# A change to a kernel

A Trainium2 kernel in raw Bass. Each change is traced through the code before it is run; then its result is given, and at the end why.

## The inputs

The reference program's inputs, by name, type and shape:

~~~text
x: float32 [16, 256, 128]
ctx_768: float32 [16, 64, 96]
L0_attn_Wq: float32 [128, 128]
L0_attn_bq: float32 [128]
L0_attn_Wk: float32 [128, 128]
L0_attn_bk: float32 [128]
L0_attn_Wv: float32 [128, 128]
L0_attn_bv: float32 [128]
L0_attn_Wo: float32 [128, 128]
L0_attn_bo: float32 [128]
L0_xattn_Wq: float32 [128, 128]
L0_xattn_bq: float32 [128]
L0_xattn_Wk: float32 [96, 128]
L0_xattn_bk: float32 [128]
L0_xattn_Wv: float32 [96, 128]
L0_xattn_bv: float32 [128]
L0_xattn_W1: float32 [128, 256]
L0_xattn_b1: float32 [256]
L0_xattn_W2: float32 [256, 128]
L0_xattn_b2: float32 [128]
L0_ffn_router_w: float32 [16, 128]
L0_ffn_gate_up_w: float32 [16, 128, 256]
L0_ffn_down_w: float32 [16, 128, 128]
L0_ffn_shared_gate_w: float32 [256, 128]
L0_ffn_shared_up_w: float32 [256, 128]
L0_ffn_shared_down_w: float32 [128, 256]
~~~

## The kernel

This version passes the check below. Parts that the changes do not touch are left out, as marked.

~~~python
import numpy as np
import concourse.bass as bass
from concourse import mybir
from contextlib import ExitStack
F32 = mybir.dt.float32
BF16 = mybir.dt.bfloat16
I32 = mybir.dt.int32
U32 = mybir.dt.uint32
ACT = mybir.ActivationFunctionType
ALU = mybir.AluOpType
AX = mybir.AxisListType
B, S, E = 16, 256, 128
# ... lines 13 to 18 left out
NE, TOPK, ED, SD = 16, 2, 128, 256
CAP = B * S + 128
TILES = B * S * TOPK // 128 + NE
ROWS = B * S * TOPK
SLOT = E + 16
RING = 8
# ... lines 25 to 59 left out
def at_least(eng, sem, value):
    if not isinstance(value, int) or value > 0:
        eng.wait_ge(sem, value)
def decoder(nc, t, out, phases="ABC"):
    ctx = ExitStack()
    with ctx:
# ... lines 66 to 78 left out
        e_ = Sems("expert_")
        h_ = Sems("shared_")
        g_ = Sems("gather_")
        X = sb("x_rows", [128, NT, E])
        constants = sb("constants", list(t["constants"].shape))
        held, at = {}, 0
# ... lines 85 to 87 left out
        ident, same_head, outside, head_of_row = (held[n] for n in ("ident", "same_head", "outside", "head_of_row"))
# ... lines 89 to 105 left out
        x3T = sb("x3T", [128, B * S])
        wgu = sb("wgu", [E, NE, 2 * ED])
        ck32 = x3T[:, 0:2 * B * M].rearrange("p (b a k) -> p b a k", a=2, k=M)
        ckres = x3T[:, 2 * B * M:4 * B * M].rearrange("p (b a k) -> p b a k", a=2, k=M)
        ckpart = wgu[:, 0:12, :].rearrange("p e h -> p (e h)").bitcast(BF16).rearrange("p (i b a k) -> p i b a k", i=3, a=2, k=M)
# ... lines 111 to 147 left out
        shT = sb("shT", [128, 6, 128])
        wd = kbd[0][:, :, :, :, :].rearrange("p j n a k -> p (j n a k)").bitcast(F32).rearrange("p (e c) -> p e c", c=E)
# ... lines 150 to 170 left out
        tile_of = sb("tile_of", [128, 4])
        tails = sb("tails", [1, NE], I32)
        tile_row = sb("tile_row", [1, 2, 128], I32)
        gate = sb("gate", [128, NT * TOPK])
        xt = [sb(f"xt{i}", [128, SLOT]) for i in range(RING)]
        xtT = [sb(f"xtT{i}", [E, 128]) for i in range(2)]
        sg = [sb(f"sg{i}", [128, ED]) for i in range(2)]
        eh = [sb(f"eh{i}", [128, ED]) for i in range(2)]
        ehT = [sb(f"ehT{i}", [ED, 128]) for i in range(2)]
        ey = [sb(f"ey{i}", [128, E]) for i in range(4)]
        sgs = probs[:, 0:4, :].rearrange("p (c i) n -> p c (i n)", c=2)
        shs = probs[:, 4:8, :].rearrange("p (c i) n -> p c (i n)", c=2)
        ring_space = [qs[0][:, :, :].rearrange("p j q -> p (j q)"), qs[1][:, :, :].rearrange("p j q -> p (j q)"),
                      kbd[1][:, :, :, :, :].rearrange("p j n a k -> p (j n a k)")]
        yrow = [ring_space[min(i // 2, 2)][:, 1024 * (i - 2 * min(i // 2, 2)):1024 * (i - 2 * min(i // 2, 2)) + 1024].bitcast(F32)
                .rearrange("p (k c) -> p k c", c=E) for i in range(RING)]
        CV_BANKS = (2, 3, 6, 7)
# ... lines 188 to 193 stand in the diff
        def loop2(eng, body, n):
            for k in (0, 1):
                body(k, 0, k)
            with eng.Fori(1, n // 2 - 1) as i:
                for k in (0, 1):
# ... lines 199 to 205 stand in the diff
                    if not isinstance(k, int) or 0 <= k - lag < n:
# ... lines 207 to 225 stand in the diff
            with eng.Fori(alone // 2, B // 2 - 1) as i:
                body(2 * i, 0, True, True)
                body(2 * i + 1, 1, True, True)
            body(B - 2, 0, True, False)
            body(B - 1, 1, False, False)
        def numbers(eng, where, most):
            return nc.values_load_multi_w_load_instructions(where, engines=[eng.engine], min_val=0, max_val=most,
                                                            skip_runtime_bounds_check_because="the plan keeps them in range")[1]
        CROSS = "B" in phases
        def routed(b):
            return "C" in phases and (not isinstance(b, int) or 0 <= b < B)
        def wait_apart(eng, *waits):
            held = [(sem, v if isinstance(v, int) else eng.to_reg(v)) for sem, v in waits]
            eng.wait_ge(w_("began"), 1)
            for sem, v in held:
                at_least(eng, sem, v)
# ... lines 242 to 244 left out
        def _(sp):
            def load(dst, src, sem="weights", **how):
                sp.dma_start(dst, src, **how).then_inc(w_(sem), 16)
# ... lines 248 to 276 left out
            def regroup(s, b, p, keys):
                at = 0 if keys else S * p
                at_least(sp, s("pair"), 4 * (b - 1))
                for k in range(3):
                    sp.wait_ge(s("part"), 3 * b + k + 1)
                    for i in range(NP):
                        if Q_PART[i] == k:
                            sp.dma_start(qs[p][16 * i:16 * i + 16, :, :], part[:, k, at:at + S]).then_inc(s("got"), 16)
                        if keys and K_PART[i] == k:
                            sp.dma_start(kbd[p][16 * i:16 * i + 16].rearrange("r j n a k -> r j (n a k)"),
                                         part[:, k, S:3 * S]).then_inc(s("got"), 16)
                    if k == 0 and not keys:
                        sp.dma_start(ckbd[p][0:KROWS, :, :, :].rearrange("r j a k -> r j (a k)"),
                                     ck_scr[:, :, :, bass.ds(2 * M * b, 2 * M)].rearrange("i r j n -> (i r) j n")).then_inc(s("got"), 16)
                        at_least(sp, s("od"), b - 1)
                        sp.dma_start(cvbd[p][:, :, :], cvbd_all[:, bass.ds(b, 1), :, :].squeeze(1)).then_inc(s("got"), 16)
                wait_apart(sp, (s("got"), GOT[keys] * b + GOT[keys]))
            regroup(s_, 0, 0, True)
            sp.wait_ge(w_("ckpart"), 3)
            for i, k in enumerate(K_PART):
                sp.dma_start(ck_scr[i].rearrange("r j n -> (r j) n"), ckpart[:, k].rearrange("p b a k -> p (b a k)")).then_inc(w_("ck_put"), 16)
            sp.wait_ge(w_("ck_put"), 16 * NP)
            load(wgu[:, :, :], t["L0_ffn_gate_up_w"].rearrange("e c h -> c e h"), "experts")
            loop(sp, lambda b, p, one, two: one and regroup(s_, b + 1, 1 - p, True))
            if "B" in phases:
                sp.wait_ge(w_("cv"), 8)
                regroup(c_, 0, 0, False)
                sp.wait_ge(w_("set"), 5)
                for e in range(NE):
                    sp.dma_start(xs[NE * CAP + 128 * e:NE * CAP + 128 * (e + 1), :], zero_rows[:, NE + e:NE + e + SLOT]).then_inc(e_("zeros"), 16)
                sp.wait_ge(s_("pair"), 4 * B)
                load(wd, t["L0_ffn_down_w"].rearrange("e c h -> c e h"), "experts")
                loop(sp, lambda b, p, one, two: one and regroup(c_, b + 1, 1 - p, False))
            ov = out.rearrange("b (u p) c -> p (b u) c", p=128)
            if "C" not in phases:
                sp.wait_ge((c_ if "B" in phases else s_)("x_new"), B)
                sp.dma_start(ov, X[:, :, :]).then_inc(w_("stored"), 16)
                sp.wait_ge(w_("stored"), 16)
                return
            sp.wait_ge(r_("tails"), 1)
            with sp.Fori(0, NE // 4) as i:
                for q, end in enumerate(numbers(sp, tails[0:1, bass.ds(4 * i, 4)], NE * CAP - 128)):
                    sp.dma_start(xs[bass.ds(end, 128), :], zero_rows[:, bass.ds(4 * i + q, SLOT)]).then_inc(e_("zeros"), 16)
            sp.wait_ge(e_("zeros"), 16 * 2 * NE)
            sp.wait_ge(r_("sent"), 64 * B)
# ... lines 322 to 336 stand in the diff
                             ys[512 * b:512 * (b + 1), :].rearrange("(u p k) c -> p u (k c)", p=128, k=TOPK)).then_inc(got, 16)
            for q in range(4):
                sp.wait_ge(e_(f"out{q}"), 16 * (TILES // 4))
            for b in range(RING):
                rows_back(b)
            for b in range(B):
                sp.wait_ge(g_("x_out"), b + 1)
                if b + RING < B:
                    rows_back(b + RING)
                sp.dma_start(ov[:, 2 * b:2 * b + 2, :], X[:, 2 * b:2 * b + 2, :]).then_inc(w_("stored"), 16)
            sp.wait_ge(w_("stored"), 16 * B)
        @block.gpsimd
        def _(pool):
            g = nc.gpsimd
            def rstd_of(s, b, mv=mv, veps=veps, rstd=rstd):
                wait_apart(pool, (s("aggr"), 2 * b + 2), (s("norm"), 2 * b))
                g.tensor_scalar(veps[:, :], mv[:, :, 1], EPS, None, ALU.add).then_inc(s("veps"), 1)
# ... lines 354 to 364 left out
            g.tensor_copy(identb[:, :], ident).then_inc(w_("ordered"), 1)
            g.memset(cvbd_all[:, :, :, :], 0.0).then_inc(w_("zeroed"), 1)
            g.memset(ck32, 0.0).then_inc(w_("zeroed"), 1)
            def add_bias(s, b, bias):
                pool.wait_ge(s("norm"), 2 * b + 2)
                g.tensor_tensor(X[:, bass.ds(2 * b, 2), :], X[:, bass.ds(2 * b, 2), :],
                                bias.unsqueeze(1).to_broadcast([128, 2, E]), ALU.add).then_inc(s("x_biased"), 1)
            def self_start(b, p):
                wait_apart(pool, (s_("xnT"), b + 1), (s_("vtok_ps"), b))
                for first, step, n, to in RUNS:
                    last = g.tensor_copy(xg[:, :, to:to + n],
                                         xnT[:, first:first + step * (n - 1) + 1:step].unsqueeze(1).to_broadcast([128, H, n]))
                last.then_inc(s_("xg"), 1)
                pool.wait_ge(s_("qk32"), 4 * b + 4)
                for dst, of in ((kg, k32), (qg, qkz)):
                    for first, step, n, to in RUNS:
                        src = of[p][:, first:first + step * (n - 1) + 1:step]
                        last = g.tensor_tensor(dst[p][:, :, to:to + n], src.unsqueeze(1).to_broadcast([128, H, n]),
                                               head_of_row[:, :].unsqueeze(2).to_broadcast([128, H, n]), ALU.mult)
                    last.then_inc(s_("kgqg"), 1)
            def self_body(b, p, one, two):
# ... lines 386 to 394 left out
                g.tensor_tensor(v, v, outside[:, :].unsqueeze(2).to_broadcast([128, NB, BLOCK]), ALU.mult).then_inc(s_("gmasked"), 1)
                wait_apart(pool, (s_("gq_rcp"), b + 1))
                g.tensor_scalar(pgq[:, :], pgq[:, :], gstat[:, 3:4], None, ALU.mult).then_inc(s_("gq_norm"), 1)
# ... lines 398 to 418 left out
            if "B" in phases:
                def route_slots(b, p):
                    pool.wait_ge(r_("counts"), b + 1)
                    g.tensor_tensor(rowpos[:, :, :], counts[:, 0:2, :],
                                    used[p][:, :].unsqueeze(1).to_broadcast([128, 2, NE]), ALU.add).then_inc(r_("rowpos"), 1)
                    g.tensor_tensor(used[1 - p][:, :], counts[:, 2, :], used[p][:, :], ALU.add).then_inc(r_("rowpos"), 1)
                    wait_apart(pool, (r_("rowpos"), 2 * b + 2), (r_("onehot"), 2 * b + 2))
                    for u in range(2):
                        g.tensor_tensor(picked[:, u, :, :], onehot[:, bass.ds(2 * b + u, 1), :, :].squeeze(1),
                                        rowpos[:, u, :].unsqueeze(1).to_broadcast([128, TOPK, NE]), ALU.mult).then_inc(r_("picked"), 1)
                    pool.wait_ge(r_("picked"), 2 * b + 2)
                    cells = picked[:, :, :, :].rearrange("p u k e -> p (u k) e")
                    for i, n in enumerate((8, 4, 2, 1)):
                        to = cells[:, :, 0:n] if n > 1 else slots[:, :].unsqueeze(2)
                        g.tensor_tensor(to, cells[:, :, 0:n], cells[:, :, n:2 * n], ALU.add).then_inc(r_("slotf"), 1)
# ... lines 434 to 437 left out
                    g.tensor_copy(xn3[p][:, :, :, E:E + 1].rearrange("p u k o -> p (u k) o").bitcast(I32),
                                  row_of[:, bass.ds(4 * b, 4)].unsqueeze(2)).then_inc(r_("named"), 1)
# ... lines 440 to 460 left out
            if "C" in phases:
                def rows_out(k, i, p):
                    wait_apart(pool, (e_("y"), k + 1))
                    pool.indirect_dma_start(ys, bass.IndirectOffsetOnAxis(xt[p][:, E:E + 1].bitcast(I32), 0),
                                            ey[p % 4][:, :], None).then_inc(e_(f"out{p % 4}"), 16)
                skewed(pool, [(rows_out, 0)], TILES)
        @block.vector
        def _(dve):
            v = nc.vector
            def context_biases():
                dve.wait_ge(w_("setup_ps"), 2)
                v.tensor_tensor(bo_[:, :], MISC[:, 0:E], rows[:, 0, :], ALU.add).then_inc(w_("bo_"), 1)
                v.tensor_tensor(cb1_[:, :], MISC[:, E:E + 2], cols[:, 6:8], ALU.add).then_inc(w_("bo_"), 1)
# ... lines 474 to 482 left out
            def stats(s, b, arrived, st=st, mv=mv):
                arrived(b)
                for u in range(2):
                    v.bn_stats(st[:, u, :], X[:, bass.ds(2 * b + u, 1), :].squeeze(1)).then_inc(s("stats"), 1)
# ... lines 487 to 489 left out
            def normalise(s, b):
                dve.wait_ge(s("rstd"), b + 1)
                at_least(dve, s("xT_ps"), b)
                for u in range(2):
                    v.tensor_scalar(xn[:, u, :], X[:, bass.ds(2 * b + u, 1), :].squeeze(1), mv[:, u, 0:1], rstd[:, u:u + 1],
                                    ALU.subtract, ALU.mult).then_inc(s("norm"), 1)
            def split_rest(s, b, p, n, at=0):
                r = res[:, 0:n]
                dve.wait_ge(s("part"), 3 * b + 1)
                v.tensor_tensor(r, qkz[p][:, 0:n], part[:, 0, at:at + n], ALU.subtract).then_inc(s("res"), 1)
                dve.wait_ge(s("res"), b + 1)
                v.tensor_copy(part[:, 1, at:at + n], r).then_inc(s("part"), 1)
                dve.wait_ge(s("part"), 3 * b + 2)
                v.tensor_tensor(part[:, 2, at:at + n], r, part[:, 1, at:at + n], ALU.subtract).then_inc(s("part"), 1)
            def row_max(s, b, u, half):
                use = 4 * b + 2 * u + half
                dve.wait_ge(s("scores"), use + 1)
                bank = P1[half]
# ... lines 508 to 520 left out
            def attended(s, b):
# ... lines 522 to 524 left out
                v.tensor_tensor(attT[:, :], OD[:, 0:S], rden[:, :], ALU.mult).then_inc(s("attT"), 1)
# ... lines 526 to 530 left out
            def self_vg(b, p):
                dve.wait_ge(s_("vtok_ps"), b + 1)
                v.tensor_tensor(vg[p][:, :], A1[:, 2 * E:3 * E], same_head[:, :], ALU.mult).then_inc(s_("vg"), 1)
            def self_end(b):
# ... lines 535 to 537 left out
                v.tensor_tensor(xb, OD[:, 0:2 * E].rearrange("p (u c) -> p u c", u=2), xb, ALU.add).then_inc(s_("x_new"), 1)
            def cross_arrived(b):
                dve.wait_ge(s_("x_new"), b + 1)
            def self_body(b, p, one, two):
# ... lines 542 to 554 left out
                v.tensor_reduce(gstat[:, 0:1], MISC[:, 0:S], AX.X, ALU.max, negate=True).then_inc(s_("gq_bias"), 1)
                dve.wait_ge(s_("gq_bias"), 2 * b + 1)
                v.tensor_scalar(gstat[:, 1:2], gstat[:, 0:1], SCALE, None, ALU.mult).then_inc(s_("gq_bias"), 1)
# ... lines 558 to 574 left out
                elif CROSS:
                    dve.wait_ge(s_("xT_ps"), B)
# ... lines 577 to 579 left out
                v.tensor_tensor(gtmp[:, :, :], MISC[:, 0:128].rearrange("p (h g) -> p h g", g=NGLOB),
                                same_head[:, ::D].unsqueeze(2).to_broadcast([128, H, NGLOB]), ALU.mult).then_inc(s_("gtmp"), 1)
# ... lines 582 to 609 left out
            if "B" in phases:
                def cross_end(b):
                    dve.wait_ge(c_("y_ps"), b + 1)
                    dve.wait_ge(c_("x_biased"), b + 1)
                    xb = X[:, bass.ds(2 * b, 2), :]
                    v.tensor_tensor(xb, OD[:, 0:2 * E].rearrange("p (u c) -> p u c", u=2), xb, ALU.add).then_inc(c_("x_new"), 1)
                number = experts[:, 0:NE]
                def route_normalise(b, p):
                    dve.wait_ge(r_("rstd"), b + 1)
                    at_least(dve, r_("sent"), 64 * (b - 1))
                    if isinstance(b, int) and b == 0:
                        dve.wait_ge(w_("set"), 7)
                    for u in range(2):
                        v.tensor_scalar(xn3[p][:, u, 0, 0:E], X[:, bass.ds(2 * b + u, 1), :].squeeze(1), mv3[:, u, 0:1],
                                        rstd3[:, u:u + 1], ALU.subtract, ALU.mult).then_inc(r_("norm"), 1)
                def route_pick(b):
# ... lines 626 to 631 left out
                    v.tensor_copy(topv[:, bass.ds(2 * b, 2), :], top8[:, :, 0:TOPK])
# ... lines 633 to 635 left out
                    for u in range(2):
                        v.tensor_tensor(onehot[:, bass.ds(2 * b + u, 1), :, :].squeeze(1), number.unsqueeze(1).to_broadcast([128, TOPK, NE]),
                                        topf[:, u, :].unsqueeze(2).to_broadcast([128, TOPK, NE]), ALU.is_equal).then_inc(r_("onehot"), 1)
                    dve.wait_ge(r_("onehot"), 2 * b + 2)
                    oh = onehot[:, bass.ds(2 * b, 2), :, :]
                    v.tensor_tensor(both[:, :, :], oh[:, :, 0, :], oh[:, :, 1, :], ALU.add).then_inc(r_("both"), 1)
# ... lines 642 to 648 left out
                def cross_body(b, p, one, two):
# ... lines 650 to 658 left out
                    if not isinstance(b, int) or b > 0:
                        cross_end(b - 1)
                    if one:
                        split_rest(c_, b + 1, 1 - p, S, (1 - p) * S)
                    route(b, p, 0)
                    if two:
                        normalise(c_, b + 2)
                    route(b, p, 1)
                    attended(c_, b)
                loop(dve, cross_body, 4)
                cross_end(B - 1)
                for b in (B, B + 1):
# ... lines 671 to 684 stand in the diff
                    step[0] += 1
                    ins.then_inc(r_("plan"), 1)
                    dve.wait_ge(r_("plan"), step[0])
                end = used[0]
                dve.wait_ge(r_("slot"), B)
                v.tensor_copy(tails[0:1, :], end[0:1, :]).then_inc(r_("tails"), 1)
                then(v.tensor_tensor(plan[:, COUNT, :], end[:, :], experts[:, NE:2 * NE], ALU.subtract))
                then(v.tensor_scalar(plani[:, 0, :], plan[:, COUNT, :], 127.0, None, ALU.add))
                then(v.tensor_scalar(plani[:, 1, :], plani[:, 0, :], 7, None, ALU.arith_shift_right))
                then(v.tensor_copy(plan[:, TL, :], plani[:, 1, :]))
                then(v.memset(plan[:, ONE, :], 1.0))
                then(v.tensor_tensor_scan(plan[:, CUM, :], plan[:, ONE, :], plan[:, TL, :], 0.0, ALU.mult, ALU.add))
                then(v.tensor_scalar(plan[:, MET, :], plan[:, CUM, :], experts[:, 2 * NE:2 * NE + 1], None, ALU.is_le))
                then(v.tensor_tensor(plan[:, AHEAD, :], plan[:, MET, :], plan[:, TL, :], ALU.mult))
                then(v.tensor_reduce(tile_of[:, 0:1], plan[:, MET, :], AX.X, ALU.add))
                then(v.tensor_reduce(tile_of[:, 1:2], plan[:, AHEAD, :], AX.X, ALU.add))
                then(v.tensor_tensor(tile_of[:, 2:3], experts[:, 2 * NE:2 * NE + 1], tile_of[:, 1:2], ALU.subtract))
                then(v.tensor_scalar(tile_of[:, 2:3], tile_of[:, 2:3], 128.0, None, ALU.mult))
# ... lines 703 to 712 stand in the diff
                def tile(k, i, p):
# ... lines 714 to 725 stand in the diff
                    for u in range(2):
                        xu = X[:, 2 * b + u:2 * b + u + 1, :].squeeze(1)
                        for k in range(TOPK):
                            if k:
                                dve.wait_ge(g_("first"), 2 * b + u + 1)
                            last = v.scalar_tensor_tensor(xu, yrow[b % RING][:, 2 * u + k, :], gate[:, 4 * b + 2 * u + k:4 * b + 2 * u + k + 1], xu,
                                                          ALU.mult, ALU.add)
# ... lines 733 to 746 stand in the diff
            a_ = nc.scalar
            def context():
                act.wait_ge(w_("setup_ps"), 1)
                for i in range(2):
                    a_.copy(ctxT[:, 512 * i:512 * i + 512], PS[2 + i][0:EC, :]).then_inc(w_("ctxT"), 1)
                act.wait_ge(w_("zeroed"), 2)
                for i in range(2):
                    act.wait_ge(w_("setup_ps"), 2 + i + 1)
                    for a in range(2):
                        h = slice(64 * a, 64 * a + 64)
                        a_.activation(ck32[h, 8 * i:8 * i + 8, a, :], PS[4 + i][h, :].rearrange("p (b k) -> p b k", k=M), ACT.Identity,
                                      bias=cols[h, 4:5]).then_inc(w_("ck32"), 1)
                for i in range(4):
                    act.wait_ge(w_("setup_ps"), 4 + i + 1)
                    value_cells(a_, cvbd_all[:, 4 * i:4 * i + 4, :, :], PS[CV_BANKS[i]], w_("cv"))
                act.wait_ge(w_("setup_ps"), 9)
                a_.copy(rwT[:, :], PS[4][:, 0:NE]).then_inc(w_("turned"), 1)
                for i in range(2):
                    a_.copy(shT[:, 3 * i:3 * i + 3, :], PS[5 + i][:, 0:384].rearrange("p (i c) -> p i c", i=3)).then_inc(w_("turned"), 1)
            def self_start(b, p):
                act.wait_ge(s_("xT_ps"), b + 1)
                at_least(act, s_("vtok_ps"), b)
                a_.copy(xnT[:, :], A0[:, 0:S]).then_inc(s_("xnT"), 1)
            def first_part(s, b, p, n, made, got, at=0):
                act.wait_ge(s("qk32"), made)
                at_least(act, s("got"), got)
                a_.copy(part[:, 0, at:at + n], qkz[p][:, 0:n]).then_inc(s("part"), 1)
            def self_start2(b, p):
                act.wait_ge(s_("qk_ps"), 2 * b + 2)
                a_.activation(qkz[p][:, 0:S], A0[:, 0:S], ACT.Identity, bias=cols[:, 0:1]).then_inc(s_("qk32"), 1)
                kz = qkz[p][:, S:3 * S].rearrange("p (n a k) -> p n a k", a=2, k=BLOCK)
                for a in range(2):
                    h = slice(64 * a, 64 * a + 64)
                    a_.activation(kz[h, :, a, :], A0[h, S:2 * S].rearrange("p (n k) -> p n k", k=BLOCK), ACT.Identity,
                                  bias=cols[h, 1:2]).then_inc(s_("qk32"), 1)
                first_part(s_, b, p, 3 * S, 4 * b + 3, GOT[True] * b)
                a_.activation(k32[p][:, :], A0[:, S:2 * S], ACT.Identity, bias=cols[:, 1:2]).then_inc(s_("qk32"), 1)
            def self_start_values(b, p):
                act.wait_ge(s_("vdup_ps"), b + 1)
                value_cells(a_, vbd[p][:, :, :, :], A1, s_("vbd"))
            def self_start3(b, p):
                act.wait_ge(s_("vtok_ps"), b + 1)
                act.wait_ge(s_("vg"), b + 1)
                a_.copy(vtok[p][:, :, :], A1[:, 0:2 * E].rearrange("p (u c) -> p u c", u=2)).then_inc(s_("vtok"), 1)
            def exps(s, b, which):
                for i in which:
# ... lines 793 to 795 left out
                    a_.activation(probs[:, 2 * i:2 * i + 2, :], P2[i % 2][:, :].rearrange("p (j q) -> p j q", j=2),
                                  ACT.Exp, scale=SCALE).then_inc(s("probs"), 1)
            def cross_start(b, p):
                act.wait_ge(c_("xT_ps"), b + 1)
                a_.copy(xnT[:, :], A0[:, 0:S]).then_inc(c_("xnT"), 1)
            def cross_start2(b, p):
                act.wait_ge(c_("q_ps"), b + 1)
                a_.activation(qkz[p][:, 0:S], A0[:, 0:S], ACT.Identity, bias=cols[:, 3:4]).then_inc(c_("qk32"), 1)
                if isinstance(b, int) and b == 0:
                    act.wait_ge(s_("got"), GOT[True] * B)
                first_part(c_, b, p, S, b + 1, GOT[False] * (b - 1), p * S)
            def cross_hidden(b):
                act.wait_ge(c_("h_ps"), b + 1)
                for i in range(2):
                    a_.activation(hT[:, i, :], MISC[:, i * S:(i + 1) * S], ACT.Relu, bias=cb1_[:, i:i + 1]).then_inc(c_("h"), 1)
            def self_body(b, p, one, two):
# ... lines 812 to 821 left out
                a_.activation(pgq[:, :], MISC[:, 0:S], ACT.Exp, bias=gstat[:, 1:2], scale=SCALE,
# ... lines 823 to 828 left out
                a_.activation(probs_g[:, :], P2[0][:, 0:S], ACT.Exp, scale=SCALE).then_inc(s_("gexp"), 1)
# ... lines 830 to 832 left out
                a_.copy(pgqT[:, :, :], MISC[:, 0:256].rearrange("p (u c) -> p u c", u=2)).then_inc(s_("pgqT"), 1)
# ... lines 834 to 840 left out
            if "B" in phases:
                def route_turn(b):
                    act.wait_ge(r_("xT_ps"), b + 1)
                    at_least(act, r_("logit_ps"), b)
                    a_.copy(x3s[:, :], A1[:, 0:S]).then_inc(r_("xnT"), 1)
                    a_.copy(x3T[:, bass.ds(S * b, S)], A1[:, 0:S]).then_inc(r_("xnT"), 1)
                def route_twin(b, p):
                    act.wait_ge(r_("norm"), 2 * b + 2)
                    a_.copy(xn3[p][:, :, 1, 0:E], xn3[p][:, :, 0, 0:E]).then_inc(r_("twin"), 1)
                def route_logits(b):
                    act.wait_ge(r_("logit_ps"), b + 1)
                    at_least(act, r_("topi"), 2 * b)
                    a_.copy(logits[:, :, :], MISC[:, 0:2 * NE].rearrange("p (u e) -> p u e", e=NE)).then_inc(r_("logits"), 1)
                def route_counts(b):
                    act.wait_ge(r_("count_ps"), b + 1)
                    at_least(act, r_("rowpos"), 2 * b)
                    a_.copy(counts[:, :, :], MISC[:, 0:3 * NE].rearrange("p (i e) -> p i e", e=NE)).then_inc(r_("counts"), 1)
                def cross_body(b, p, one, two):
# ... lines 859 to 862 left out
                    if not isinstance(b, int) or b > 0:
# ... lines 864 to 873 left out
                loop(act, cross_body, 4)
                cross_hidden(B - 1)
                for b in (B - 2, B - 1):
                    if routed(b):
                        route_turn(b)
                        route_twin(b, b % 2)
                        route_logits(b)
                        route_counts(b)
# ... lines 882 to 911 stand in the diff
            pe.wait_ge(w_("weights"), 16 * W_LOADS)
            def context():
                pe.wait_ge(w_("later"), 16 * W_LATER)
                for i in range(B * M // 128):
                    last = tr(PS[2 + i // 4][0:EC, (i % 4) * 128:(i % 4) * 128 + 128], ctx_rows[:, i, :], ident[:, :])
                last.then_inc(w_("setup_ps"), 1)
                mm(MISC[:, 0:E], cols[:, 2:3].to_broadcast([128, 128]), wo[:, :], start=True, stop=True)
                for i in range(2):
                    last = mm(MISC[:, E + i:E + i + 1], cw1[:, i * 128:(i + 1) * 128], cols[:, 5:6], start=True, stop=True)
# ... lines 921 to 923 left out
                for i in range(2):
                    mm(PS[4 + i][:, :], cwk[:, :], ctxT[:, 512 * i:512 * i + 512], start=True, stop=True).then_inc(w_("setup_ps"), 1)
                for i in range(4):
                    if CV_BANKS[i] == 7:
                        pe.wait_ge(w_("bo_"), 2)
                    for j in range(4):
                        bb = 4 * i + j
                        for a in range(2):
                            last = mm(PS[CV_BANKS[i]][64 * a:64 * a + 64, j * 128:(j + 1) * 128], ctxT[:, bb * M:(bb + 1) * M], cwv[:, :],
# ... lines 933 to 936 left out
                tr(PS[4][:, 0:NE], rw_rows[:, :], ident[0:NE, 0:NE])
                for i in range(6):
                    last = tr(PS[5 + i // 3][:, (i % 3) * 128:(i % 3) * 128 + 128], sh_rows[:, i, :], ident[:, :])
# ... lines 940 to 944 left out
            def columns(s, b, free):
                pe.wait_ge(s("norm"), 2 * b + 2)
                at_least(pe, s("qk32"), free * b)
                for u in range(2):
                    last = tr(A0[:, u * 128:(u + 1) * 128], xn[:, u, :], ident[:, :])
                last.then_inc(s("xT_ps"), 1)
            def self_project(b, p):
                pe.wait_ge(s_("xnT"), b + 1)
                for i, w in enumerate((wq, wk)):
                    mm(A0[:, i * S:(i + 1) * S], w[:, :], xnT[:, :], start=True, stop=True).then_inc(s_("qk_ps"), 1)
            def self_values(b):
                at_least(pe, s_("vtok"), b)
                at_least(pe, s_("vg"), b)
                for n in range(NB):
                    for a in range(2):
                        last = mm(A1[64 * a:64 * a + 64, n * E:(n + 1) * E], xnT[:, n * BLOCK:(n + 1) * BLOCK], wv[:, :], start=True, stop=True)
                last.then_inc(s_("vdup_ps"), 1)
            def self_project2(b, p):
                pe.wait_ge(s_("vbd"), 2 * b + 2)
                pe.wait_ge(s_("xg"), b + 1)
                for u in range(2):
                    mm(A1[:, u * E:(u + 1) * E], xnT[:, u * 128:(u + 1) * 128], wv[:, :], start=True, stop=True)
                mm(A1[:, 2 * E:3 * E], xg[:, :, :].rearrange("p h g -> p (h g)"), wv[:, :],
                   start=True, stop=True).then_inc(s_("vtok_ps"), 1)
            def turn_shift(s, b):
                pe.wait_ge(s("mpart"), 2 * b + 2)
                for u in range(2):
                    last = tr(P1[1][:, :].bitcast(BF16)[SHIFT:128, u * 128:(u + 1) * 128],
                              mparts[:, u, :, :].rearrange("p i h -> p (i h)"), identb[:, :])
                last.then_inc(s("mT_ps"), 1)
            def weigh(s, b, p, i, values, blocks):
                pe.wait_ge(s("probs"), 4 * b + i + 1)
                w = S // blocks
                for n in range(blocks):
                    for jj, j in enumerate(STEP_PAIRS[i]):
                        rows = 32 * (j // 2)
                        mm(OD[rows:rows + 32, n * w:(n + 1) * w], values(n, j), probs[:, 2 * i + jj, n * w:(n + 1) * w],
                           start=(j % 2 == 0 and n == 0), stop=False, skip_group_check=True)
                for jj, j in enumerate(STEP_PAIRS[i]):
                    rows = 32 * (j // 2)
                    last = mm(OD[rows:rows + 32, S:2 * S], key_ones[:, j % 2, :], probs[:, 2 * i + jj, :],
# ... lines 986 to 992 left out
            def cross_project(b, p):
                pe.wait_ge(c_("xnT"), b + 1)
                mm(A0[:, 0:S], cwq[:, :], xnT[:, :], start=True, stop=True).then_inc(c_("q_ps"), 1)
            def self_body(b, p, one, two):
# ... lines 997 to 1002 left out
                for u in range(2):
                    for half in range(2):
                        if u == 0:
                            at_least(pe, s_("mT") if half else s_("nmax"), (3 * b if half else 4 * b))
                        else:
                            pe.wait_ge(s_("nmax"), 4 * b + half + 1)
# ... lines 1009 to 1026 left out
                mm(MISC[:, 0:S], qg[p][:, :, :].rearrange("p h g -> p (h g)"), k32[p][:, :], start=True, stop=True).then_inc(s_("gq_ps"), 1)
# ... lines 1028 to 1053 left out
                mm(P2[0][:, 0:S], shift_glob[SHIFT:128, :], qs[p][SHIFT:128, 0, :], start=False, stop=True).then_inc(s_("gk_ps"), 1)
# ... lines 1055 to 1060 left out
                mm(OD[:, S:2 * S], same_head[:, :], probs_g[:, :], start=False, stop=True, skip_group_check=True).then_inc(s_("od"), 1)
# ... lines 1062 to 1077 left out
            if "B" in phases:
# ... lines 1079 to 1083 left out
                def cross_out(b):
# ... lines 1085 to 1088 left out
                    last.then_inc(c_("y_ps"), 1)
                def route_turn(b, p):
                    pe.wait_ge(r_("norm"), 2 * b + 2)
                    at_least(pe, r_("xnT"), 2 * b)
                    for u in range(2):
                        last = tr(A1[:, u * 128:(u + 1) * 128], xn3[p][:, u, 0, 0:E], ident[:, :])
                    last.then_inc(r_("xT_ps"), 1)
                def route_logits(b):
                    pe.wait_ge(r_("xnT"), 2 * b + 2)
                    for u in range(2):
                        last = mm(MISC[:, u * NE:(u + 1) * NE], x3s[:, u * 128:(u + 1) * 128], rwT[:, :], start=True, stop=True)
                    last.then_inc(r_("logit_ps"), 1)
                def route_count(b):
                    pe.wait_ge(r_("both"), b + 1)
                    mm(MISC[:, 0:NE], aheadb[:, 0:128], both[:, 0, :], start=True, stop=True)
                    mm(MISC[:, NE:2 * NE], aheadb[:, 0:128], both[:, 1, :], start=True, stop=False)
                    mm(MISC[:, NE:2 * NE], aheadb[:, 128:256], both[:, 0, :], start=False, stop=True)
                    mm(MISC[:, 2 * NE:3 * NE], aheadb[:, 128:256], both[:, 0, :], start=True, stop=False)
                    mm(MISC[:, 2 * NE:3 * NE], aheadb[:, 128:256], both[:, 1, :], start=False, stop=True).then_inc(r_("count_ps"), 1)
                def cross_body(b, p, one, two):
# ... lines 1109 to 1111 left out
                    for u in range(2):
                        for half in range(2):
                            if u == 0:
                                at_least(pe, c_("mT") if half else c_("nmax"), (3 * b if half else 4 * b))
                            else:
                                pe.wait_ge(c_("nmax"), 4 * b + half + 1)
                            for j in range(4):
                                last = mm(P1[half][:, j * 128:(j + 1) * 128], qs[p][0:KROWS, 4 * half + j, u * 128:(u + 1) * 128],
                                          ckbd[p][0:KROWS, 4 * half + j, :, :].rearrange("r a k -> r (a k)"), start=True, stop=True)
# ... lines 1121 to 1123 left out
                        if u == 0 and (not isinstance(b, int) or b > 0):
# ... lines 1125 to 1127 left out
                    if not isinstance(b, int) or b > 0:
# ... lines 1129 to 1132 left out
                    def pair(i):
                        pe.wait_ge(c_("mT"), 3 * b + (2 if i < 2 else 3))
                        for jj, j in enumerate(STEP_PAIRS[i]):
                            last = mm(P2[i % 2][:, jj * S:(jj + 1) * S], ckbd[p][:, j, :, :].rearrange("p a k -> p (a k)"), qs[p][:, j, :],
# ... lines 1137 to 1158 left out
                if routed(B - 3):
                    pe.wait_ge(r_("counts"), B - 2)
                cross_hidden(B - 1)
                cross_out(B - 1)
                for b in (B - 2, B - 1):
                    if routed(b):
                        if b == B - 1:
                            route_turn(b, 1)
                        at_least(pe, r_("counts"), b)
# ... lines 1168 to 1232 stand in the diff
        src = bank[64 * a:64 * a + 64, :].rearrange("p (ng jj a d) -> p ng jj a d", jj=2, a=2, d=D)[:, :, :, a, :]
        full = dst[64 * a:64 * a + 64].rearrange("p n (g jj) c -> p (n g) (jj c)", jj=2)
        for jj in range(2):
            cell = jj * 48 + a * D
            last = eng.copy(full[:, :, cell:cell + D], src[:, :, jj, :])
        last.then_inc(sem, 1)
_INS = ["x", "ctx_768", "L0_attn_Wq", "L0_attn_bq", "L0_attn_Wk", "L0_attn_bk", "L0_attn_Wv", "L0_attn_bv",
        "L0_attn_Wo", "L0_attn_bo", "L0_xattn_Wq", "L0_xattn_bq", "L0_xattn_Wk", "L0_xattn_bk", "L0_xattn_Wv",
        "L0_xattn_bv", "L0_xattn_W1", "L0_xattn_b1", "L0_xattn_W2", "L0_xattn_b2", "L0_ffn_router_w",
# ... lines 1242 to 1256 left out
~~~

## The check

Each version is built for the chip and then run in the instruction-level simulator with its race detector on. The run must end, and the outputs must be finite and agree with the reference within bounds. A version can fail by a data race, a semaphore race, a deadlock, NaN or inf, wrong values, a read of memory that it has not written, or a refusal by the build. The simulator fills memory that was never written with NaN and refuses most reads of bytes that still belong to an earlier tile.

## Change 1, to the kernel above

~~~diff
--- before.py
+++ after.py
@@ -188,6 +188,8 @@
         PS = [ctx.enter_context(nc.psum_tensor(f"ps{i}", [128, 512], F32)) for i in range(8)]
         A0, A1, MISC = PS[0], PS[1], PS[7]
         P1, P2, OD = PS[2:4], PS[4:6], PS[6]
+        XT, GU, HT, YT = PS[0], PS[1:3], PS[3], PS[4]
+        SHARED_IN, SHARED_OUT = PS[5:7], PS[7]
         ck_scr = nc.dram_tensor("ck_scr", (NP, 2 * D, PAIRS, 2 * B * M), BF16, kind="Internal").ap()
         xs = nc.dram_tensor("expert_in", (NE * CAP + NE * 128, SLOT), F32, kind="Internal").ap()
         ys = nc.dram_tensor("expert_out", (ROWS + 2 * NE * 128, E), F32, kind="Internal").ap()
@@ -199,7 +201,9 @@
                     body(2 * i + k, i, k)
             for k in (0, 1):
                 body(n - 2 + k, n // 2 - 1, k)
-        def skewed(eng, stages, n, before=None):
+        EARLY = 2
+        MIXED = B // 2 - EARLY
+        def skewed(eng, stages, n, mixed=None):
             most = max(lag for _, lag in stages)
             def at(k, i, q):
                 for f, lag in stages:
@@ -207,19 +211,16 @@
                         f(k - lag, i - (lag + RING - 1 - q) // RING, (q - lag) % RING)
             for k in range(RING):
                 at(k, 0, k)
-            with eng.Fori(1, n // RING) as i:
-                if before:
-                    before(i)
+            with eng.Fori(1, MIXED + 1) as i:
+                for q in range(RING):
+                    if mixed:
+                        mixed(i + EARLY - 1, q)
+                    at(RING * i + q, i, q)
+            with eng.Fori(MIXED + 1, n // RING) as i:
                 for q in range(RING):
                     at(RING * i + q, i, q)
             for k in range(n, n + most):
                 at(k, k // RING, k % RING)
-        EARLY = 2
-        def later_units(shared, after=None):
-            for u in range(EARLY, B // 2):
-                shared(u, u // 2, u % 2)
-                if after:
-                    after(u)
         def loop(eng, body, alone=2):
             for b in range(alone):
                 body(b, b % 2, True, True)
@@ -322,15 +323,9 @@
             sp.wait_ge(e_("tile_row"), 1)
             def tile_in(k, i, p):
                 wait_apart(sp, (e_("xT_ps"), k - 3), (e_(f"out{p % 4}"), 16 * (2 * i + p // 4 - 1) if not isinstance(i, int) or i > 0 else 0))
-                if isinstance(k, int):
-                    first = sp.value_load(tile_row[0:1, 0, bass.ds(k, 1)], min_val=0, max_val=NE * CAP + 128 * (NE - 1))
-                else:
-                    first = loaded_first[p]
+                first = sp.value_load(tile_row[0:1, 0, bass.ds(k, 1)], min_val=0, max_val=NE * CAP + 128 * (NE - 1))
                 sp.dma_start(xt[p][:, :], xs[bass.ds(first, 128), :]).then_inc(e_(f"in{p % 4}"), 16)
-            loaded_first = []
-            def load_first(i):
-                loaded_first[:] = numbers(sp, tile_row[0:1, 0, bass.ds(RING * i, RING)], NE * CAP + 128 * (NE - 1))
-            skewed(sp, [(tile_in, 0)], TILES, load_first)
+            skewed(sp, [(tile_in, 0)], TILES)
             def rows_back(b):
                 got, base = (g_(f"got{b % 4}"), 0) if b % RING < 4 else (e_(f"in{b % 4}"), 16 * (TILES // 4))
                 sp.dma_start(yrow[b % RING][:, :, :].rearrange("p (u k) c -> p u (k c)", k=TOPK),
@@ -671,14 +666,23 @@
                     for stage in range(2):
                         route(b, b % 2, stage)
             if "C" in phases:
-                def shared(u, i, p):
-                    for c in range(2):
-                        dve.wait_ge(h_("silu"), 2 * u + c + 1)
-                        at_least(dve, h_("y_ps"), u)
-                        v.tensor_tensor(shs[:, c, :], PS[2 * c + 1][:, :], sgs[:, c, :], ALU.mult).then_inc(h_("h"), 1)
+                def shared_gated(u, c, bank):
+                    dve.wait_ge(h_("silu"), 2 * u + c + 1)
+                    at_least(dve, h_("y_ps"), u)
+                    v.tensor_tensor(shs[:, c, :], bank[:, :], sgs[:, c, :], ALU.mult).then_inc(h_("h"), 1)
+                def shared_end(u, bank):
                     dve.wait_ge(h_("y_ps"), u + 1)
                     xu = X[:, bass.ds(4 * u, 4), :]
-                    v.tensor_tensor(xu, PS[4 + p][:, :].rearrange("p (t c) -> p t c", t=4), xu, ALU.add).then_inc(h_("x"), 1)
+                    v.tensor_tensor(xu, bank[:, :].rearrange("p (t c) -> p t c", t=4), xu, ALU.add).then_inc(h_("x"), 1)
+                def shared(u):
+                    for c in range(2):
+                        shared_gated(u, c, (SHARED_IN[1], GU[1])[c])
+                    shared_end(u, (SHARED_OUT, HT)[u])
+                def mixed(u, q):
+                    if q in (2, 4):
+                        shared_gated(u, q // 2 - 1, SHARED_IN[1])
+                    if q == 7:
+                        shared_end(u, SHARED_OUT)
                 COUNT, TL, CUM, MET, AHEAD, ONE = range(6)
                 step = [0]
                 def then(ins):
@@ -703,10 +707,10 @@
                 then(v.scalar_tensor_tensor(tile_of[:, 2:3], tile_of[:, 0:1], float(CAP), tile_of[:, 2:3], ALU.mult, ALU.add))
                 then(v.tensor_scalar(tile_of[:, 2:3], tile_of[:, 2:3], float(NE * CAP + 128 * (NE - 1)), None, ALU.min))
                 v.tensor_scalar(tile_of[:, 3:4], tile_of[:, 0:1], float(NE - 1), None, ALU.min).then_inc(e_("tile_of"), 1)
-                shared(0, 0, 0)
+                shared(0)
                 dve.wait_ge(e_("map_ps"), 1)
-                v.tensor_copy(tile_row[0:1, :, :], MISC[0:1, 0:256].rearrange("p (i k) -> p i k", i=2)).then_inc(e_("tile_row"), 1)
-                shared(1, 0, 1)
+                v.tensor_copy(tile_row[0:1, :, :], XT[0:1, 0:256].rearrange("p (i k) -> p i k", i=2)).then_inc(e_("tile_row"), 1)
+                shared(1)
                 dve.wait_ge(g_("gate_exp"), 1)
                 then(v.tensor_scalar(gate[:, :], gate[:, :], 1.0, None, ALU.add))
                 then(v.reciprocal(gate[:, :], gate[:, :]))
@@ -714,12 +718,12 @@
                     dve.wait_ge(e_("silu"), k + 1)
                     at_least(dve, e_("hT_ps"), k - 1)
                     p = p % 2
-                    v.tensor_tensor(eh[p][:, :], PS[2 + p][:, ED:2 * ED], sg[p][:, :], ALU.mult).then_inc(e_("h"), 1)
+                    v.tensor_tensor(eh[p][:, :], GU[p][:, ED:2 * ED], sg[p][:, :], ALU.mult).then_inc(e_("h"), 1)
                 def tile_end(k, i, p):
                     dve.wait_ge(e_("y_ps"), k + 1)
                     at_least(dve, e_(f"out{p % 4}"), 16 * (2 * i + p // 4))
-                    v.tensor_copy(ey[p % 4][:, :], PS[6 + p % 2][:, 0:E]).then_inc(e_("y"), 1)
-                skewed(dve, [(tile, 0), (tile_end, 2)], TILES)
+                    v.tensor_copy(ey[p % 4][:, :], YT[:, 0:E]).then_inc(e_("y"), 1)
+                skewed(dve, [(tile, 0), (tile_end, 2)], TILES, mixed)
                 def combine(b):
                     got, base = (g_(f"got{b % 4}"), 0) if b % RING < 4 else (e_(f"in{b % 4}"), 16 * (TILES // 4))
                     dve.wait_ge(got, base + 16 * (b // RING + 1))
@@ -733,14 +737,8 @@
                             if k == 0:
                                 last.then_inc(g_("first"), 1)
                     last.then_inc(g_("x_out"), 1)
-                def two_combined(u):
-                    if u > EARLY:
-                        for b in (2 * (u - EARLY - 1), 2 * (u - EARLY - 1) + 1):
-                            combine(b)
-                dve.wait_ge(h_("x"), EARLY)
-                later_units(shared, two_combined)
                 dve.wait_ge(h_("x"), B // 2)
-                for b in range(B - 2 * EARLY - 2, B):
+                for b in range(B):
                     combine(b)
         @block.scalar
         def _(act):
@@ -882,30 +880,32 @@
             if "C" in phases:
                 act.wait_ge(r_("both"), B)
                 a_.activation(gate[:, :], topv[:, :, :].rearrange("p t k -> p (t k)"), ACT.Exp, scale=-1.0).then_inc(g_("gate_exp"), 1)
-                def shared(u, i, p):
+                def shared_silu(u, c, bank):
+                    act.wait_ge(h_("gu_ps"), 2 * u + c + 1)
+                    at_least(act, h_("h"), 2 * (u - 1) + c + 1)
+                    a_.activation(sgs[:, c, :], bank[:, :], ACT.Silu).then_inc(h_("silu"), 1)
+                for u in range(EARLY):
                     for c in range(2):
-                        act.wait_ge(h_("gu_ps"), 2 * u + c + 1)
-                        at_least(act, h_("h"), 2 * u)
-                        a_.activation(sgs[:, c, :], PS[2 * c][:, :], ACT.Silu).then_inc(h_("silu"), 1)
-                shared(0, 0, 0)
-                shared(1, 0, 1)
+                        shared_silu(u, c, (SHARED_IN[0], GU[0])[c])
+                def mixed(u, q):
+                    if q in (1, 3):
+                        shared_silu(u, q // 2, SHARED_IN[0])
                 def turn(k, i, p):
                     act.wait_ge(e_("xT_ps"), k + 1)
                     at_least(act, e_("gu_ps"), k - 1)
                     p = p % 2
-                    a_.copy(xtT[p][:, :], PS[p][:, 0:128]).then_inc(e_("xtT"), 1)
+                    a_.copy(xtT[p][:, :], XT[:, 0:128]).then_inc(e_("xtT"), 1)
                 def silu(k, i, p):
                     act.wait_ge(e_("gu_ps"), k + 1)
                     at_least(act, e_("h"), k - 1)
                     p = p % 2
-                    a_.activation(sg[p][:, :], PS[2 + p][:, 0:ED], ACT.Silu).then_inc(e_("silu"), 1)
+                    a_.activation(sg[p][:, :], GU[p][:, 0:ED], ACT.Silu).then_inc(e_("silu"), 1)
                 def turn_h(k, i, p):
                     act.wait_ge(e_("hT_ps"), k + 1)
                     at_least(act, e_("y_ps"), k - 1)
                     p = p % 2
-                    a_.copy(ehT[p][:, :], PS[4 + p][:, 0:128]).then_inc(e_("ehT"), 1)
-                skewed(act, [(turn, 0), (silu, 1), (turn_h, 2)], TILES)
-                later_units(shared)
+                    a_.copy(ehT[p][:, :], HT[:, 0:128]).then_inc(e_("ehT"), 1)
+                skewed(act, [(turn, 0), (silu, 1), (turn_h, 2)], TILES, mixed)
         @block.tensor
         def _(pe):
             mm, tr = nc.tensor.matmul, nc.tensor.transpose
@@ -1168,65 +1168,66 @@
                         route_logits(b)
                         route_count(b)
             if "C" in phases:
-                def shared_in(u, i, p, c):
-                    at_least(pe, h_("h"), 2 * (u - 1) + c + 1 if not isinstance(u, int) or u > 0 else 0)
+                def shared_in(u, c, banks):
+                    at_least(pe, h_("h"), 2 * u + c - (0 if banks is SHARED_IN else 1))
                     for k in range(2):
-                        last = mm(PS[2 * c + k][:, :], shT[:, 2 * k + c, :], x3T[:, bass.ds(512 * u, 512)], start=True, stop=True)
+                        last = mm(banks[k][:, :], shT[:, 2 * k + c, :], x3T[:, bass.ds(512 * u, 512)], start=True, stop=True)
                     last.then_inc(h_("gu_ps"), 1)
-                def shared_out(u, i, p):
-                    pe.wait_ge(h_("h"), 2 * u + 2)
-                    at_least(pe, h_("x"), u - 1)
-                    for j in range(4):
+                def shared_out(u, half, bank):
+                    if half == 0:
+                        pe.wait_ge(h_("h"), 2 * u + 2)
+                        at_least(pe, h_("x"), u)
+                    for j in (2 * half, 2 * half + 1):
                         for c in range(2):
-                            last = mm(PS[4 + p][:, j * E:(j + 1) * E], shs[:, c, j * 128:(j + 1) * 128], shT[:, 4 + c, :], start=(c == 0), stop=(c == 1))
-                    last.then_inc(h_("y_ps"), 1)
-                def shared(u, i, p):
-                    shared_in(u, i, p, 0)
-                    shared_in(u, i, p, 1)
-                    shared_out(u, i, p)
+                            last = mm(bank[:, j * E:(j + 1) * E], shs[:, c, j * 128:(j + 1) * 128], shT[:, 4 + c, :], start=(c == 0), stop=(c == 1))
+                    if half == 1:
+                        last.then_inc(h_("y_ps"), 1)
+                def shared(u):
+                    shared_in(u, 0, SHARED_IN)
+                    shared_in(u, 1, GU)
+                    for half in range(2):
+                        shared_out(u, half, (SHARED_OUT, HT)[u])
+                def mixed(u, q):
+                    if q in (0, 2):
+                        shared_in(u, q // 2, SHARED_IN)
+                    if q in (5, 6):
+                        shared_out(u, q - 5, SHARED_OUT)
                 pe.wait_ge(r_("xnT"), 2 * B)
                 pe.wait_ge(c_("x_new"), B)
                 pe.wait_ge(r_("counts"), B)
-                shared(0, 0, 0)
+                shared(0)
                 pe.wait_ge(e_("tile_of"), 1)
                 for i in range(2):
-                    last = tr(MISC[0:1, i * 128:(i + 1) * 128], tile_of[:, 2 + i:3 + i], ident[:, :])
+                    last = tr(XT[0:1, i * 128:(i + 1) * 128], tile_of[:, 2 + i:3 + i], ident[:, :])
                 last.then_inc(e_("map_ps"), 1)
-                shared(1, 0, 1)
+                shared(1)
                 pe.wait_ge(h_("x"), EARLY)
                 pe.wait_ge(e_("tile_row"), 1)
                 pe.wait_ge(w_("experts"), 32)
-                loaded = []
-                def load_experts(i):
-                    loaded[:] = numbers(pe, tile_row[0:1, 1, bass.ds(RING * i - 3, RING + 2)], NE - 1)
-                def expert_of(k, place):
-                    if isinstance(k, int):
-                        return pe.value_load(tile_row[0:1, 1, bass.ds(k, 1)], min_val=0, max_val=NE - 1)
-                    return loaded[place]
+                def expert_of(k):
+                    return pe.value_load(tile_row[0:1, 1, bass.ds(k, 1)], min_val=0, max_val=NE - 1)
                 def turn(k, i, p):
                     pe.wait_ge(e_(f"in{p % 4}"), 16 * (2 * i + p // 4 + 1))
-                    at_least(pe, e_("xtT"), k - 1)
-                    tr(PS[p % 2][:, 0:128], xt[p][:, 0:E], ident[:, :]).then_inc(e_("xT_ps"), 1)
+                    at_least(pe, e_("xtT"), k)
+                    tr(XT[:, 0:128], xt[p][:, 0:E], ident[:, :]).then_inc(e_("xT_ps"), 1)
                 def gate_up(k, i, p):
-                    which = expert_of(k, (p + 1) % RING + 2)
+                    which = expert_of(k)
                     p = p % 2
                     pe.wait_ge(e_("xtT"), k + 1)
                     at_least(pe, e_("h"), k - 1)
-                    mm(PS[2 + p][:, 0:2 * ED], xtT[p][:, :], wgu[:, bass.ds(which, 1), :].squeeze(1), start=True, stop=True).then_inc(e_("gu_ps"), 1)
+                    mm(GU[p][:, 0:2 * ED], xtT[p][:, :], wgu[:, bass.ds(which, 1), :].squeeze(1), start=True, stop=True).then_inc(e_("gu_ps"), 1)
                 def turn_h(k, i, p):
                     p = p % 2
                     pe.wait_ge(e_("h"), k + 1)
-                    at_least(pe, e_("ehT"), k - 1)
-                    tr(PS[4 + p][:, 0:128], eh[p][:, :], ident[:, :]).then_inc(e_("hT_ps"), 1)
+                    at_least(pe, e_("ehT"), k)
+                    tr(HT[:, 0:128], eh[p][:, :], ident[:, :]).then_inc(e_("hT_ps"), 1)
                 def down(k, i, p):
-                    which = expert_of(k, (p + 3) % RING)
+                    which = expert_of(k)
                     p = p % 2
                     pe.wait_ge(e_("ehT"), k + 1)
-                    at_least(pe, e_("y"), k - 1)
-                    mm(PS[6 + p][:, 0:E], ehT[p][:, :], wd[:, bass.ds(which, 1), :].squeeze(1), start=True, stop=True).then_inc(e_("y_ps"), 1)
-                skewed(pe, [(turn, 0), (gate_up, 1), (turn_h, 2), (down, 3)], TILES, load_experts)
-                pe.wait_ge(e_("y"), TILES)
-                later_units(shared)
+                    at_least(pe, e_("y"), k)
+                    mm(YT[:, 0:E], ehT[p][:, :], wd[:, bass.ds(which, 1), :].squeeze(1), start=True, stop=True).then_inc(e_("y_ps"), 1)
+                skewed(pe, [(turn, 0), (gate_up, 1), (turn_h, 2), (down, 3)], TILES, mixed)
 W_LOADS, W_LATER = 6, 19
 def value_cells(eng, dst, bank, sem):
     for a in range(2):
~~~

### Trace

Step 1. The diff in order.
- PSUM names: XT = PS[0], GU = PS[1:3], HT = PS[3], YT = PS[4], SHARED_IN = PS[5:7], SHARED_OUT = PS[7].
- `skewed`: `before` is replaced by `mixed(i + EARLY - 1, q)`, called ahead of `at` for trips 1 to MIXED. `later_units` is removed.
- SP `tile_in`: one `value_load` per tile, no batched load.
- DVE: `shared` is split into `shared_gated` and `shared_end`, with a mixed schedule at q = 2, 4, 7. The map is read from XT, `tile` reads GU, `tile_end` reads YT, and `combine` runs for all b after h_("x") reaches 8.
- ACT: `shared_silu` at q = 1, 3; `turn` reads XT and `turn_h` reads HT.
- PE: `shared_in` at q = 0, 2 and `shared_out` halves at q = 5, 6. XT, HT and YT are single banks, so their waits go from k - 1 to k. `expert_of` loads per use.

Step 2. Trip counts. B = 16, so there are 8 units, EARLY = 2 and MIXED = 6. TILES = 16*256*2//128 + 16 = 80, and n // RING = 10. The first loop has i = 1..6 and u = i + 1 = 2..7; the second has i = 7..9. Units 0 and 1 are done before, so each unit runs once. Tiles 8 to 79 are each issued once. The counts agree.

Step 3. Does unit 0 overwrite a bank still in use by the earlier phase? PE first writes PS5 and PS6. `OD` is PS6, last read by `cross_end(B - 1)`, and `pe.wait_ge(c_("x_new"), B)` covers it. GU[0] is A1, covered by `r_("xnT"), 2 * B`. SHARED_OUT is MISC, covered by `pe.wait_ge(r_("counts"), B)`. The P1 and P2 banks feed scores and probabilities that precede the final x_new, although some of those lines are left out.

Step 4. Units 0 and 1. `shared_in(0, 0)` fills PS5/PS6 and `shared_in(0, 1, GU)` fills PS1/PS2. ACT reads PS5 then PS1, and DVE reads PS6 then PS2: the same pairs. h reaches 2. `shared_in(1, 0, SHARED_IN)` waits for 2*1+0 = 2 and `shared_in(1, 1, GU)` for 2+1-1 = 2, by which point both reads of each pair are over. Outputs go to PS7 and then PS3 on both PE and DVE. After both units h = 4, y_ps = 2 and x = 2.

Step 5. The map in XT. PE transposes into PS0 after `e_("tile_of")`; DVE copies after `map_ps`. The next writer of PS0 is `turn(0)`, behind `pe.wait_ge(e_("tile_row"), 1)`. That reuse is ordered.

Step 6. Single banks in the tile pipeline. `turn` waits `at_least(pe, e_("xtT"), k)`, so copy k-1 has left XT. `turn_h` waits ehT >= k, and `down` waits y >= k. With one buffer, k is exactly the count of finished readers. GU keeps two banks and waits h >= k-1, which retires tile k-2. HT, used by unit 1, is free by `pe.wait_ge(h_("x"), EARLY)`.

Step 7. Do the steps of the mixed loop wait in a consistent order? Trip i = 1, u = 2, starts with h_("h") = 4. PE prologue steps 0..7 issue gate_up 0..6, since gate_up has lag 1.
- PE q = 0: `shared_in(2, 0)` waits h >= 4, met. It fills PS5/PS6 and raises gu_ps of `h_` to 5. Then at(8) gives turn(8), gate_up(7).
- PE q = 1: at(9) gives turn(9), gate_up(8). `e_("gu_ps")` can now reach 9.
- PE q = 2: `mixed` comes ahead of `at(10)`. `shared_in(2, 1, SHARED_IN)` waits h >= 2*2+1-0 = 5. Here `banks is SHARED_IN` is true, so 0 is subtracted.

Step 8. Who raises h to 5? Only DVE's `shared_gated(2, 0, ...)`, called at DVE q = 2, after DVE has passed at(8) and at(9). DVE's stages are `[(tile, 0), (tile_end, 2)]`, so at(9) runs tile(9), whose first line is `dve.wait_ge(e_("silu"), k + 1)`: it needs 10.

Step 9. Who raises e_("silu") to 10? ACT's `silu(9)`, lag 1, so in ACT's at(10). It waits `e_("gu_ps")` >= 10, which is gate_up(9). On PE, gate_up(9) has lag 1 and sits in PE's at(10), directly behind the `shared_in(2, 1)` that is waiting.

The ring is PE: h >= 5 before gate_up(9); DVE: silu(9) before the gate that makes h = 5; ACT: gate_up(9) before silu(9).

Step 10. Could something break the ring? Could ACT reach silu(9) otherwise? Its at(10) first runs turn(10), needing xT_ps >= 11, also behind PE's wait. Could h come from another source? The printed expert counters use `e_("h")`, with a different prefix from `h_`. Could PE pass the wait? The Trainium skill says only LDWEIGHTS may be pulled ahead of in-flight matmuls; MATMULs start and complete in program order, so gate_up(9), in the same stream behind an unmet wait, does not run first. Could `at_least` skip it? u is a loop value, so the wait is emitted. No printed line opens the ring.

Step 11. The other mixed waits. PE q = 5 needs h >= 2u+2, from DVE q = 4 after tile(8i+3). That needs gate_up(8i+3), in PE step 8i+4, ahead of q = 5: consistent. ACT q = 1 needs PE q = 0. ACT q = 3 needs PE q = 2, the stuck call. DVE q = 7 needs y_ps after PE q = 6, and tile(8i+6) needs gate_up(8i+6) in step 8i+7, whose PE `mixed` does nothing. Only the q = 2 call is out of order.

Step 12. Other places. sgs reuse is guarded by h >= 2(u-1)+c+1, and shs reuse by `at_least(dve, h_("y_ps"), u)`. SHARED_OUT is guarded by x >= u at half 0, with half 1 following before y_ps rises. `combine` after h_("x") = 8 keeps X updates ordered on DVE. The new value_loads read tile_row after its semaphore; the register cost of many loads per loop body cannot be formed from the printed lines.

Step 13. Weighing. No race was found on the way to tile 9. The ring of steps 7 to 9 depends on no timing: PE, ACT and DVE must stop in the first mixed trip. SP then stalls too, its tile loads waiting on xT_ps, and no output is completed. The forecast is a deadlock.

Verdict before the run: it deadlocks (chance of passing: 3 in 100).

### Result

The version deadlocked.

~~~text
DeadlockException: Deadlock detected!
simulate(): machine quiescent with 13 timeline(s) still parked — deadlock:
  Core 0: PE waits for DVE, DVE waits for ACT, ACT waits for PE.
  The program has branches, so an instruction said to be still to come may never run.
  Core 0: PE is stuck at I-7007 (Matmult, kernel.py:1174): shared_h (Sem219) is 4 and must be >= 5. DVE I-3468 (TensorTensor, kernel.py:672) would add 1, but comes 6 instructions after I-3455, where DVE is stuck; 1 more instruction would add to it.
  Core 0: DVE is stuck at I-3455 (EventSemaphore, just before kernel.py:721): expert_silu (Sem223) is 9 and must be >= 10. ACT I-4446 (Activation, kernel.py:902) adds 1 on each pass of its loop, and ACT is stuck in that loop at I-4479; 16 more instructions would add to it.
  Core 0: ACT is stuck at I-4479 (EventSemaphore, just before kernel.py:897): expert_xT_ps (Sem121) is 10 and must be >= 11. PE I-6890 (Matmult, kernel.py:1212) adds 1 on each pass of its loop, and PE is stuck in that loop at I-7007; 15 more instructions would add to it.
  Core 0: PL is stuck at I-1849 (RegisterMove, just before kernel.py:459): expert_y (Sem170) is 7 and must be >= 8. DVE I-3451 (TensorCopy, kernel.py:725) adds 1 on each pass of its loop, and DVE is stuck in that loop at I-3455; 17 more instructions would add to it.
  Core 0: SP is stuck at I-747 (EventSemaphore, just before kernel.py:326): expert_xT_ps (Sem121) is 10 and must be >= 11. PE I-6890 (Matm
~~~

## Trying a fix

Steps 7 to 9 found this ring. The message shows PE at `shared_in(2, 1, SHARED_IN)` with shared_h 4 of 5, DVE with expert_silu 9 of 10, ACT with expert_xT_ps 10 of 11. The repair must issue `at(10)` before that call; other mixed calls are ordered.

~~~diff
--- before.py
+++ after.py
@@ -1189,5 +1189,5 @@
                         shared_out(u, half, (SHARED_OUT, HT)[u])
                 def mixed(u, q):
-                    if q in (0, 2):
+                    if q in (0, 3):
                         shared_in(u, q // 2, SHARED_IN)
                     if q in (5, 6):
~~~

At q = 3, PE has issued turn(8i+2) and gate_up(8i+1), so ACT can run silu(8i+1) and DVE can finish tile(8i+1) and raise h to 2u+1. 3 // 2 is still 1, and ACT's q = 3 and DVE's q = 4 calls still find their producer ahead. Bank counts stay the same. The remaining risk is a later fault hidden by the deadlock, such as a race in the new bank reuse; the printed waits show none. Chance of passing: 88 in 100.

The patched version passed the check.

The pass confirms that PE's second `shared_in` call can follow at(8i+2); the patched version was not run on a chip. The wait keeps its count, so the patch cures the fault. It gives up one tile step of lead for that call over ACT's at q = 3. "The repair must issue `at(10)` before that call" is too strong: by the code, moving DVE's first gate to q = 1 would also open the ring (not run).

## Why change 1 failed

The rule comes from the code. A gate at DVE q has passed tile(8i+q-1), which needs gate_up(8i+q-1) from PE step 8i+q, so PE may wait for that gate only at a later q. The kernel before the change gave c = 1 its own banks, waited only for the previous unit, and ran its units outside the tile loop.

A chip would hang too: the waits cannot be satisfied, a cause of hangs the Trainium skill names.

The trace in hindsight. The forecast of a deadlock was right. Steps 7 to 9 decided it, and they hold. Step 10 adds turn(10), where the message finds ACT parked, one stage ahead of the silu(9) wait of step 9. Step 13's SP stall on `xT_ps` is confirmed as well.

Step 3 rested partly on left-out lines for the last uses of P1 and P2; the patched version's pass reported no race there. Step 12 left the register cost of the per-tile loads open: this version built, and the patched version, which keeps those loads, passed, which settles it for the build.

To carry over. When work is interleaved into a skewed pipeline, list for each new wait the step of the engine that raises it, and check that everything ahead of that increment needs from the waiting engine, directly or through a third engine, only what stands ahead of the wait.
